# Extra idle fills on the Pool queue among the paced gathers and scatters

A Trainium2 kernel in raw Bass, reviewed for correctness before it was run.

## The reference

~~~python
import numpy as np
import jax
import jax.numpy as jnp
def _softmax(x, axis=-1):
    return jax.nn.softmax(x, axis=axis)
def _gelu(x):
    return jax.nn.gelu(x, approximate=True)
def _silu(x):
    return jax.nn.silu(x)
def _sigmoid(x):
    return jax.nn.sigmoid(x)
def _layernorm(x, axis=-1, eps=1e-05):
    m = jnp.mean(x, axis=axis, keepdims=True)
    v = jnp.var(x, axis=axis, keepdims=True)
    return (x - m) / jnp.sqrt(v + eps)
def _scatter_add(tgt, idx, src, axis=0):
    return tgt.at[idx].add(src)
def _segment_sum(src, seg, n):
    return jax.ops.segment_sum(src, seg, n)
kernel_name = 'mk_prb_d1_jaxref_r8_b5fa3d'
def setup_inputs(seed: int=0):
    np.random.seed(seed)
    _w = jnp.asarray
    def _L0_attn_setup():
        import jax, jax.numpy as jnp
        import numpy as np
        import math
        D = 256
        K = 64
        NUM_HEADS = 32
        HEAD_DIM = K // NUM_HEADS
        SPARSITY = 0.1
        LN_EPS = 1e-05
        key = jax.random.key(seed)
        ks = jax.random.split(key, 12)
        B, S = (1, 128)
        sc = 0.02
        inp = {'x': jax.random.normal(ks[0], (B, S, D), dtype=jnp.float32), 'gamma': jnp.ones((D,), jnp.float32), 'beta': jnp.zeros((D,), jnp.float32), 'W1': jax.random.normal(ks[1], (128, D), jnp.float32) * sc, 'b1': jnp.zeros((128,), jnp.float32), 'W2': jax.random.normal(ks[2], (64, 128), jnp.float32) * sc, 'b2': jnp.zeros((64,), jnp.float32), 'W3': jax.random.normal(ks[3], (1, 64), jnp.float32) * sc, 'b3': jnp.zeros((1,), jnp.float32), 'Wqkv': jax.random.normal(ks[4], (3 * K, D), jnp.float32) * sc, 'bqkv': jnp.zeros((3 * K,), jnp.float32), 'Wout': jax.random.normal(ks[5], (D, K), jnp.float32) * sc, 'bout': jnp.zeros((D,), jnp.float32)}
        return inp
    _L0_attn_in = _L0_attn_setup()
    def _L0_ffn_setup():
        import jax, jax.numpy as jnp
        import numpy as np
        B, S, D = (4, 512, 256)
        E, K, I, J = (8, 2, 176, 704)
        CAP_FACTOR = 1.25
        STD = 0.02
        def _moe_routed(x_flat, router, w_up_gate, w_down):
            T, d = x_flat.shape
            logits = jnp.einsum('td,de->te', x_flat, router)
            topk_logits, sel = jax.lax.top_k(logits, K)
            cw = jax.nn.softmax(topk_logits, axis=-1).astype(x_flat.dtype)
            C = int(np.ceil(T * K / E * CAP_FACTOR))
            e_flat = sel.reshape(-1)
            oh = jax.nn.one_hot(e_flat, E, dtype=jnp.int32)
            pos_all = jnp.cumsum(oh, axis=0) - oh
            pos = jnp.take_along_axis(pos_all, e_flat[:, None], axis=1)[:, 0]
            valid = pos < C
            safe_pos = jnp.where(valid, pos, C)
            tok = jnp.repeat(jnp.arange(T), K)
            buf = jnp.zeros((E, C, d), x_flat.dtype).at[e_flat, safe_pos].set(x_flat[tok], mode='drop')
            gate_up = jnp.einsum('ecd,edm->ecm', buf, w_up_gate)
            gate, up = jnp.split(gate_up, [I], axis=-1)
            h = jax.nn.silu(gate) * up
            out_buf = jnp.einsum('eci,eid->ecd', h, w_down)
            gathered = out_buf[e_flat, jnp.minimum(safe_pos, C - 1)]
            gathered = gathered * valid[:, None].astype(x_flat.dtype)
            w = cw.reshape(-1)
            y = jnp.zeros((T, d), x_flat.dtype).at[tok].add(w[:, None] * gathered)
            return y
        def _shared_mlp(x_flat, shared_w_up_gate, shared_w_down):
            gu = jnp.einsum('td,dm->tm', x_flat, shared_w_up_gate)
            gate, up = jnp.split(gu, [J], axis=-1)
            return jnp.einsum('tm,md->td', jax.nn.silu(gate) * up, shared_w_down)
        key = jax.random.key(seed)
        kx, kr, ku, kd, ksu, ksd = jax.random.split(key, 6)
        x = jax.random.normal(kx, (B, S, D), dtype=jnp.float32)
        router = STD * jax.random.truncated_normal(kr, -3, 3, (D, E), dtype=jnp.float32)
        w_up_gate = STD * jax.random.truncated_normal(ku, -3, 3, (E, D, 2 * I), dtype=jnp.float32)
        w_down = STD * jax.random.truncated_normal(kd, -3, 3, (E, I, D), dtype=jnp.float32)
        shared_w_up_gate = STD * jax.random.truncated_normal(ksu, -3, 3, (D, 2 * J), dtype=jnp.float32)
        shared_w_down = STD * jax.random.truncated_normal(ksd, -3, 3, (J, D), dtype=jnp.float32)
        return {'x': x, 'router': router, 'w_up_gate': w_up_gate, 'w_down': w_down, 'shared_w_up_gate': shared_w_up_gate, 'shared_w_down': shared_w_down}
    _L0_ffn_in = _L0_ffn_setup()
    _d = {'L0_attn_x': _L0_attn_in['x'], 'L0_attn_gamma': _L0_attn_in['gamma'], 'L0_attn_beta': _L0_attn_in['beta'], 'L0_attn_W1': _L0_attn_in['W1'], 'L0_attn_b1': _L0_attn_in['b1'], 'L0_attn_W2': _L0_attn_in['W2'], 'L0_attn_b2': _L0_attn_in['b2'], 'L0_attn_W3': _L0_attn_in['W3'], 'L0_attn_b3': _L0_attn_in['b3'], 'L0_attn_Wqkv': _L0_attn_in['Wqkv'], 'L0_attn_bqkv': _L0_attn_in['bqkv'], 'L0_attn_Wout': _L0_attn_in['Wout'], 'L0_attn_bout': _L0_attn_in['bout'], 'L0_ffn_router': _L0_ffn_in['router'], 'L0_ffn_w_up_gate': _L0_ffn_in['w_up_gate'], 'L0_ffn_w_down': _L0_ffn_in['w_down'], 'L0_ffn_shared_w_up_gate': _L0_ffn_in['shared_w_up_gate'], 'L0_ffn_shared_w_down': _L0_ffn_in['shared_w_down']}
    _x0 = _d['L0_attn_x']
    _d['L0_attn_x'] = jax.random.normal(jax.random.fold_in(jax.random.key(seed), 1), (16, 256, 256), dtype=_x0.dtype)
    del _x0
    return _d
def reference(L0_attn_x, L0_attn_gamma, L0_attn_beta, L0_attn_W1, L0_attn_b1, L0_attn_W2, L0_attn_b2, L0_attn_W3, L0_attn_b3, L0_attn_Wqkv, L0_attn_bqkv, L0_attn_Wout, L0_attn_bout, L0_ffn_router, L0_ffn_w_up_gate, L0_ffn_w_down, L0_ffn_shared_w_up_gate, L0_ffn_shared_w_down):
    def _L0_attn_ref(x, gamma, beta, W1, b1, W2, b2, W3, b3, Wqkv, bqkv, Wout, bout):
        import jax, jax.numpy as jnp
        import numpy as np
        import math
        D = 256
        K = 64
        NUM_HEADS = 32
        HEAD_DIM = K // NUM_HEADS
        SPARSITY = 0.1
        LN_EPS = 1e-05
        B, S, d = x.shape
        mu = jnp.mean(x, -1, keepdims=True)
        var = jnp.var(x, -1, keepdims=True)
        xn = (x - mu) * jax.lax.rsqrt(var + LN_EPS) * gamma + beta
        h = jnp.einsum('bsd,fd->bsf', xn, W1)
        pair = jax.nn.relu(h[:, :, None, :] - h[:, None, :, :] + b1)
        pair = jax.nn.relu(jnp.einsum('bijf,gf->bijg', pair, W2) + b2)
        sim = jnp.einsum('bijg,og->bijo', pair, W3)[..., 0] + b3[0]
        diag = jnp.arange(S)
        sim = sim.at[:, diag, diag].set(0.0)
        k_sparse = max(1, int(S * SPARSITY))
        _, top_idx = jax.lax.top_k(sim, k_sparse)
        mask = jnp.full((B, S, S), -jnp.inf, dtype=x.dtype)
        bidx = jnp.arange(B)[:, None, None]
        iidx = jnp.arange(S)[None, :, None]
        mask = mask.at[bidx, iidx, top_idx].set(0.0)
        qkv = jnp.einsum('bsd,ed->bse', xn, Wqkv) + bqkv
        q, k, v = jnp.split(qkv, 3, axis=-1)
        def heads(t):
            return t.reshape(B, S, NUM_HEADS, HEAD_DIM).transpose(0, 2, 1, 3)
        q, k, v = (heads(q), heads(k), heads(v))
        scores = jnp.einsum('bhid,bhjd->bhij', q, k) / math.sqrt(HEAD_DIM)
        scores = scores + mask[:, None, :, :]
        attn = jax.nn.softmax(scores, axis=-1)
        ao = jnp.einsum('bhij,bhjd->bhid', attn, v)
        ao = ao.transpose(0, 2, 1, 3).reshape(B, S, K)
        out = jnp.einsum('bsk,dk->bsd', ao, Wout) + bout
        return x + out
    def _L0_ffn_ref(x, router, w_up_gate, w_down, shared_w_up_gate, shared_w_down):
        import jax, jax.numpy as jnp
        import numpy as np
        B, S, D = (4, 512, 256)
        E, K, I, J = (8, 2, 176, 704)
        CAP_FACTOR = 1.25
        STD = 0.02
        def _moe_routed(x_flat, router, w_up_gate, w_down):
            T, d = x_flat.shape
            logits = jnp.einsum('td,de->te', x_flat, router)
            topk_logits, sel = jax.lax.top_k(logits, K)
            cw = jax.nn.softmax(topk_logits, axis=-1).astype(x_flat.dtype)
            C = int(np.ceil(T * K / E * CAP_FACTOR))
            e_flat = sel.reshape(-1)
            oh = jax.nn.one_hot(e_flat, E, dtype=jnp.int32)
            pos_all = jnp.cumsum(oh, axis=0) - oh
            pos = jnp.take_along_axis(pos_all, e_flat[:, None], axis=1)[:, 0]
            valid = pos < C
            safe_pos = jnp.where(valid, pos, C)
            tok = jnp.repeat(jnp.arange(T), K)
            buf = jnp.zeros((E, C, d), x_flat.dtype).at[e_flat, safe_pos].set(x_flat[tok], mode='drop')
            gate_up = jnp.einsum('ecd,edm->ecm', buf, w_up_gate)
            gate, up = jnp.split(gate_up, [I], axis=-1)
            h = jax.nn.silu(gate) * up
            out_buf = jnp.einsum('eci,eid->ecd', h, w_down)
            gathered = out_buf[e_flat, jnp.minimum(safe_pos, C - 1)]
            gathered = gathered * valid[:, None].astype(x_flat.dtype)
            w = cw.reshape(-1)
            y = jnp.zeros((T, d), x_flat.dtype).at[tok].add(w[:, None] * gathered)
            return y
        def _shared_mlp(x_flat, shared_w_up_gate, shared_w_down):
            gu = jnp.einsum('td,dm->tm', x_flat, shared_w_up_gate)
            gate, up = jnp.split(gu, [J], axis=-1)
            return jnp.einsum('tm,md->td', jax.nn.silu(gate) * up, shared_w_down)
        b, s, d = x.shape
        x_flat = x.reshape(b * s, d)
        routed = _moe_routed(x_flat, router, w_up_gate, w_down)
        shared = _shared_mlp(x_flat, shared_w_up_gate, shared_w_down)
        return (routed + shared).reshape(b, s, d)
    x = L0_attn_x
    xn = _layernorm(x, axis=-1)
    x = x + _L0_attn_ref(xn, L0_attn_gamma, L0_attn_beta, L0_attn_W1, L0_attn_b1, L0_attn_W2, L0_attn_b2, L0_attn_W3, L0_attn_b3, L0_attn_Wqkv, L0_attn_bqkv, L0_attn_Wout, L0_attn_bout) + _L0_ffn_ref(xn, L0_ffn_router, L0_ffn_w_up_gate, L0_ffn_w_down, L0_ffn_shared_w_up_gate, L0_ffn_shared_w_down)
    return x
_drawn_inputs = setup_inputs
def setup_inputs(seed=0):
    import zlib
    import numpy as np
    out = dict(_drawn_inputs(seed))
    spreads = {'L0_attn_gamma': (1.0, 0.6),
     'L0_attn_beta': (0.0, 0.8),
     'L0_attn_b1': (0.0, 0.8),
     'L0_attn_b2': (0.0, 0.8),
     'L0_attn_bqkv': (0.0, 0.8),
     'L0_attn_bout': (0.0, 0.734)}
    factors = {'L0_attn_W1': 8.0,
     'L0_attn_W2': 8.0,
     'L0_attn_W3': 8.0,
     'L0_attn_Wqkv': 8.0,
     'L0_attn_Wout': 5.594,
     'L0_ffn_router': 8.0,
     'L0_ffn_w_up_gate': 8.0,
     'L0_ffn_w_down': 8.0,
     'L0_ffn_shared_w_up_gate': 4.22,
     'L0_ffn_shared_w_down': 4.214}
    for name, (base, spread) in spreads.items():
        noise = np.random.default_rng([zlib.crc32(name.encode()), seed]).standard_normal(out[name].shape)
        drawn = base * np.exp(spread * noise) if base else spread * noise
        out[name] = jnp.asarray(drawn.astype(out[name].dtype))
    for name, factor in factors.items():
        out[name] = (out[name] * factor).astype(out[name].dtype)
    return out
~~~

## The kernel before

This version passed the check below.

Parts that the change does not touch are left out, as marked.

~~~python
import concourse.bass as bass
from concourse import mybir
from contextlib import ExitStack
def lsn_attention_moe_block(
    nc: bass.Bass,
    x_d: bass.AP,
    gamma_d: bass.AP,
    beta_d: bass.AP,
    w1t_d: bass.AP,
    b1_d: bass.AP,
    w2t_d: bass.AP,
    b2_d: bass.AP,
    w3_d: bass.AP,
    b3_d: bass.AP,
    wqkvt_d: bass.AP,
    bqkv_d: bass.AP,
    woutt_d: bass.AP,
    bout_d: bass.AP,
    router_d: bass.AP,
    wug_d: bass.AP,
    wdn_d: bass.AP,
    swug_d: bass.AP,
    swdn_d: bass.AP,
    out_d: bass.AP,
):
    f32 = mybir.dt.float32
    u32 = mybir.dt.uint32
    f32r = mybir.dt.float32r
    ALU = mybir.AluOpType
    ACT = mybir.ActivationFunctionType
    AX = mybir.AxisListType.X
    ds = bass.ds
    P = 128
    NB, S, D = x_d.shape
    DC = D // P
    NT = NB * S // P
    HALVES = S // P
    F1, G2 = w2t_d.shape
    KD = woutt_d.shape[0]
    HEADS, HD = 32, KD // 32
    TOPK = max(1, int(S * 0.1))
    ROUNDS = (TOPK + 7) // 8
    EPS = 1e-5
    SCALE = float(HD) ** -0.5
    E = router_d.shape[1]
    TOKENS = NB * S
    CAP = -(-TOKENS * 2 * 5 // (E * 4))
    SLOTS = E * CAP
    I = wdn_d.shape[1]
    TAIL = 64
    IM = I - TAIL
    J = swdn_d.shape[0]
    JC = (J - TAIL) // P
    LOWEST = -3.0e38
    UNIT = 4
    STEP_ROWS = 2 * UNIT
    STEPS = P // STEP_ROWS
    BSTEPS = HALVES * STEPS
    R1 = 4
    R2 = 8
    L3_BEHIND = 4
    NPE = CAP // P
    GPE = NPE // 2
    GB = 2 * GPE
    CT = 4
    NCH = NT // CT
    BEHIND = 3
    XE = 4
    IDLE = 1200
    RING = 4
    AHEAD = 2
    x_t = x_d.rearrange("b (h p) d -> p (b h) d", p=P)
    out_t = out_d.rearrange("b (h p) d -> p (b h) d", p=P)
    kv_dram = nc.dram_tensor("kv_rows", (TOKENS, 2 * KD), f32, kind="Internal").ap()
    slot_dram = nc.dram_tensor("slot_inputs", (SLOTS, D), f32, kind="Internal").ap()
    xn_dram = nc.dram_tensor("xn_rows", (P, TOKENS // P, D), f32, kind="Internal").ap()
    yslot_dram = nc.dram_tensor("slot_outputs", (SLOTS, D), f32, kind="Internal").ap()
    ctx = ExitStack()
    with ctx:
        def sb(name, shape, dt=f32):
            return ctx.enter_context(nc.sbuf_tensor(name, shape, dt))
        def sem(name):
            return ctx.enter_context(nc.semaphore(name))
        xT1 = sb("xT1", [P, DC, TOKENS])
        qao = sb("qao", [P, NT, KD])
        router = sb("router", [P, DC, E])
        w2t = sb("w2t", [F1, G2])
        w3win = sb("w3win", [2 * G2, 64])
        gamma = sb("gamma", [P, DC])
        beta = sb("beta", [P, DC])
        b1 = sb("b1", [F1, 1])
        b2 = sb("b2", [2 * G2, 1])
        b3 = sb("b3", [P, 1])
        bout = sb("bout", [P, D])
        ident = sb("ident", [P, P])
        earlier = sb("earlier", [P, P])
        ones = sb("ones", [P, P])
        iota8 = sb("iota8", [P, E])
        batch_row = sb("batch_row", [P, NB])
        route_w = sb("route_w", [P, NT, 2])
        slot_get = sb("slot_get", [P, NT, 2], u32)
        slot_put = sb("slot_put", [P, NT * 2], u32)
        ARENA = 39584
        arena = sb("arena", [P, ARENA])
        arena_at = nc.sbuf_base - 4 * ARENA
        taken = [0]
        def halves(name, n, *dims):
            pair = []
            for half in ("high", "low"):
                pair.append(nc.alloc_sbuf_tensor_at(f"{name}_{half}", [P, *dims], f32r, offset=arena_at + 4 * taken[0]))
                part(n)
            return pair
        def under(n, *dims):
            taken[0] -= n
            return part(n, *dims)
        def part(n, *dims):
            at = taken[0]
            taken[0] = at + n
            assert taken[0] <= ARENA
            view = arena[:, at:at + n]
            if len(dims) == 1:
                return view.rearrange("p (a b) -> p a b", a=dims[0])
            if len(dims) == 2:
                return view.rearrange("p (a b c) -> p a b c", a=dims[0], b=dims[1])
            return view
        h_both = part(2 * TOKENS, 2)
        hneg, hb = (h_both[:, k:k + 1, :].rearrange("p o n -> p (o n)") for k in range(2))
        rows_base = taken[0]
        r1 = part(R1 * STEP_ROWS * S, R1, STEP_ROWS)
        taken[0] += 4096
        attn_base = taken[0]
        kvg = part(2 * TOPK * 2 * KD, 2, TOPK)
        prod_at = taken[0]
        prod = part(TOPK * KD, TOPK)
        taken[0] = prod_at
        pve = part(TOPK * (KD + HEADS), TOPK)
        sc = part(TOPK * HEADS, TOPK)
        z1 = part(S)
        z_both = part(HALVES * S, HALVES)
        z0, z_late = (z_both[:, h:h + 1, :].rearrange("p o n -> p (o n)") for h in range(HALVES))
        h_now = [part(2 * S, 2), sb("h_now1", [P, 2, S])[:, :, :]]
        hneg_now, hb_now = ([h[:, k:k + 1, :].rearrange("p o n -> p (o n)") for h in h_now] for k in range(2))
        pair_end = taken[0]
        KEPT = ARENA - NT * D
        assert pair_end <= KEPT
        taken[0] = KEPT
        xn1 = part(NT * D, NT)
        taken[0] = KEPT
        r2 = part(R2 * 2 * 512, R2)
        top8 = sb("top8", [P, ROUNDS, 8])
        idx8 = sb("idx8", [P, ROUNDS, 8], u32)
        gidx = sb("gidx", [P, 2, ROUNDS * 8], u32)
        smax = sb("smax", [P, HEADS])
        srec = sb("srec", [P, HEADS])
        off_diag = sb("off_diag", [P, HALVES, S])
        taken[0] = rows_base + R1 * STEP_ROWS * S
        kvs = part(HALVES * 2 * KD, HALVES)
        zeros = part(SLOTS // P * D // NB)
        idle_cols = part(IDLE)
        assert taken[0] <= attn_base
        taken[0] = attn_base
        w1t = part(DC * F1, DC)
        wqkvt = part(DC * 3 * KD, DC)
        bqkv = part(3 * KD)
        xn1s = part(HALVES * D, HALVES)
        xn2s = part(HALVES * D, HALVES)
        xT1s = part(DC * S, DC)
        xn2T = part(DC * S, DC)
        stats = part(2 * HALVES * 6, 2, HALVES)
        mv = part(2 * HALVES * 2, 2, HALVES)
        veps = part(2 * HALVES, 2)
        rstd = part(2 * HALVES, 2)
        neg_half = part(HALVES)
        assert taken[0] <= attn_base + TOPK * 2 * KD
        FIRST_PUT = 9
        early_rows = []
        taken[0] = attn_base
        for i in range(FIRST_PUT):
            if i == TOPK * 2 * KD // (HALVES * D):
                taken[0] = prod_at
            early_rows.append(part(HALVES * D, HALVES))
        assert taken[0] <= prod_at + TOPK * (KD + 2 * HEADS)
        taken[0] = attn_base + TOPK * 2 * KD
        logits = part(NT * E, NT)
        best = part(NT * E, NT)
        besti = part(NT * E, NT).bitcast(u32)
        expert = part(NT * 2, NT)
        dlog = part(NT)
        edlog = part(NT)
        eden = part(NT)
        hot = [part(NT * E, NT) for _ in range(2)]
        hots = part(NT * E, NT)
        filled = part(NT * E, NT)
        base = part(NT * E, NT)
        hotpos = [part(NT * E, NT) for _ in range(2)]
        pos = part(NT * 2, NT)
        posc = part(NT * 2, NT)
        slotf = part(NT * 2, NT)
        over = part(NT * 2, NT)
        valid = part(NT * 2, NT)
        assert taken[0] <= attn_base + 2 * TOPK * 2 * KD
        taken[0] = 0
        xe = [part(2 * D, 2) for _ in range(XE)]
        wug_r, wdn_r, wug, wdn = [], [], [], []
        for i in range(2):
            wug_r.append(halves(f"wug{i}", DC * 2 * I, DC, 2 * I))
            wug.append(under(DC * 2 * I, DC))
            wdn_r.append(halves(f"wdn{i}", 2 * D, 2, D))
            wdn.append(under(2 * D, 2))
        assert taken[0] <= 2 * TOKENS
        xTe_r = [halves(f"xTe{i}", DC * 256, DC, 256) for i in range(AHEAD + 1)]
        sge = [part(2 * 256, 2) for _ in range(2)]
        hTe_r = [halves(f"hTe{i}", 2 * 256, 2, 256) for i in range(BEHIND)]
        oute = [part(2 * D, 2) for _ in range(2)]
        experts_end = taken[0]
        swdn_r = halves("swdn", (JC + 1) * D, JC + 1, D)
        swdn = under((JC + 1) * D, JC + 1)
        assert taken[0] <= attn_base
        taken[0] = KEPT
        swug_r = halves("swug", DC * 2 * J, DC, 2 * J)
        swug = under(DC * 2 * J, DC)
        xT_r = [halves("xT0", DC * 512, DC, 512)]
        taken[0] = 0
        resid = part(CT * D, CT)
        xnb = part(CT * D, CT)
        hTs_r = [halves(f"hTs{i}", 512, 512) for i in range(RING)]
        xT_r.append(halves("xT1", DC * 512, DC, 512))
        ys = [part(CT * 2 * D, CT, 2) for _ in range(2)]
        fin = [part(CT * D, CT) for _ in range(2)]
        assert taken[0] <= experts_end
        xstage = sb("xstage", [P, HALVES, D])
        istage = sb("istage", [P, HALVES * 2], u32)
        sgs = [xstage[:, :, :].rearrange("p h d -> p (h d)"), off_diag[:, :, :].rearrange("p h s -> p (h s)")]
        sge.append(xstage[:, :, :])
        ps = ctx.enter_context(nc.psum_tensor("ps", [P, 8, 512], f32))
        ps_t1 = ps[:, 0, :].rearrange("p (c s) -> p c s", c=DC)
        ps_t2 = ps[:, 1, :].rearrange("p (c s) -> p c s", c=DC)
        ps_h = ps[:, 2, 0:S]
        ps_qkv = ps[:, 3, :].rearrange("p (h n) -> p h n", h=HALVES)
        ps_logit = ps[:, 4, 0:HALVES * E].rearrange("p (h n) -> p h n", h=HALVES)
# ... lines 241 to 340 left out
        START = 1
        started = [*ln_step, logits_ready, logits_saved, t1_ready, t2_ready, xT1s_ready, xn2T_ready, h_saved, qkv_ready, qkv_saved, kv_stored,
                   xT1_kept]
        FIRST_CONSTS, LATE_CONSTS = 16 * (5 + 2 * DC), 16 * 7
        LN = [3 * HALVES + 2, 3 * HALVES + 1]
        TS = 3 * ROUNDS - 1
        FOLDS = (12, 6, 3, 2, 1)
        SUBBED, PV_DONE = 4, 5
        AS = PV_DONE + len(FOLDS) + 2
        MADE = 11 + HALVES
        ROWS_AHEAD = 2
        LAG = 3
        GATHER_AT = 9
        PREP = 2 * CT
        SM = JC + 1
        SLOTS_S = NCH * SM
        GROUPS = BSTEPS // 2
        COPY, MOVE = 17, 20
# ... lines 359 to 364 left out
        UG_HIGH = {GPE * e - 3: e for e in range(1, E)}
        UG_LOW = {GPE * e - 2: e for e in range(1, E)}
        DN_HIGH = {GPE * e: e for e in range(1, E)}
        DN_LOW = {GPE * e + 1: e for e in range(1, E)}
        ALL = GB * (E // 2)
        EXP_AT = 0
        SWUG_HIGH, SWUG_LOW = {29: 0, 31: 1}, {32: 0, 34: 1}
        SWDN_HIGH, SWDN_LOW = 34, 37
        EXP_GROUP = {5: NT - 4, 25: NT - 3}
        TOKENS_HIGH, TOKENS_LOW = 36, 38
        EXP_SLOT = {10: NT - 2, 33: NT - 1}
# ... lines 376 to 385 left out
            return ps[0:KD, 3, :]
        def ps_out(n, tiles=1):
            return ps[:, 4 + n:4 + n + tiles, 0:D]
        block = ctx.enter_context(nc.Block())
        @block.sync
        def _(sp):
            def load_x(b):
                sp.dma_start(xn1[:, ds(b * HALVES, HALVES), :], x_t[:, ds(b * HALVES, HALVES), :]).then_inc(x_loaded, 16)
            def load_const(dst, src, done):
                sp.dma_start(dst, src).then_inc(done, 16)
            load_x(0)
            for s in started:
                sp.sem_inc(s, START)
            load_const(router[:, :, :], router_d.rearrange("(c p) f -> p c f", p=P), first_loaded)
            load_const(w1t[:, :, :], w1t_d.rearrange("(c p) f -> p c f", p=P), first_loaded)
            for c in range(DC):
                load_const(gamma[:, c:c + 1], gamma_d[c * P:(c + 1) * P].rearrange("(p o) -> p o", o=1), first_loaded)
            for c in range(DC):
                load_const(beta[:, c:c + 1], beta_d[c * P:(c + 1) * P].rearrange("(p o) -> p o", o=1), first_loaded)
            sp.wait_ge(x_loaded, 16)
            load_x(1)
            load_const(wqkvt[:, :, :], wqkvt_d.rearrange("(c p) f -> p c f", p=P), first_loaded)
            load_const(b1[:, :], b1_d.rearrange("(p o) -> p o", o=1), first_loaded)
            load_const(bqkv[:, :], bqkv_d.partition_broadcast(P), first_loaded)
            load_const(w2t[:, :], w2t_d, late_loaded)
            sp.wait_ge(x_loaded, 32)
            load_x(2)
            load_const(b2[0:G2, :], b2_d.rearrange("(p o) -> p o", o=1), late_loaded)
            load_const(b2[G2:2 * G2, :], b2_d.rearrange("(p o) -> p o", o=1), late_loaded)
            load_const(b3[:, :], b3_d.partition_broadcast(P), late_loaded)
            load_const(bout[:, :], bout_d.partition_broadcast(P), late_loaded)
            sp.wait_ge(made, 1)
            load_const(w3win[0:G2, 32:33], w3_d.rearrange("o g -> g o"), late_loaded)
            load_const(w3win[G2:2 * G2, 33:34], w3_d.rearrange("o g -> g o"), late_loaded)
            LOADS = 4
            sp.wait_ge(x_loaded, 48)
            load_x(3)
            sp.wait_ge(made, 2)
            zv = slot_dram.rearrange("(k p n) d -> p k (n d)", k=NB, p=P)
            def store_batch(b):
                sp.dma_start(zv[:, ds(b, 1), :].rearrange("p k n -> p (k n)"), zeros).then_inc(slots_zeroed, 16)
                sp.wait_ge(ln_step[0], START + (b + 1) * LN[0])
                sp.dma_start(xn_dram[:, ds(b * HALVES, HALVES), :], xn1[:, ds(b * HALVES, HALVES), :]).then_inc(xn_spilled, 16)
                sp.wait_ge(qkv_saved, START + b * 2 + 2)
                sp.dma_start(kv_dram[ds(b * S, S), :].rearrange("(h p) n -> p h n", p=P), kvs)\
                  .then_inc(kv_stored, 16)
            with sp.Fori(0, NB - LOADS) as b:
                sp.wait_ge(x_loaded, b * 16 + 16 * LOADS)
                load_x(b + LOADS)
                store_batch(b)
            with sp.Fori(NB - LOADS, NB) as b:
                store_batch(b)
            sp.wait_ge(route_done, 1)
            sp.wait_ge(xn_spilled, 16 * NB)
            for i in range(FIRST_PUT):
                sp.dma_start(early_rows[i], xn_dram[:, i * HALVES:(i + 1) * HALVES, :]).then_inc(early_staged[i], 16)
            def stage(i):
                sp.dma_start(xstage[:, 0, :], xn_dram[:, ds(i + FIRST_PUT * HALVES, 1), :].rearrange("p o d -> p (o d)")).then_inc(staged, 16)
                sp.dma_start(istage[:, 0:2], slot_put[:, ds((i + FIRST_PUT * HALVES) * 2, 2)]).then_inc(staged, 16)
            stage(0)
            with sp.Fori(1, NT - FIRST_PUT * HALVES) as i:
                sp.wait_ge(scattered, i * 32 + 16 * 2 * HALVES * FIRST_PUT)
                stage(i)
            sp.wait_ge(batch_copied, NB)
            def expert_rows(dram, g):
                return dram[ds(g // GPE * CAP, CAP), :].rearrange("(p n) d -> p n d", p=P)[:, 2 * (g % GPE):2 * (g % GPE) + 2, :]
            def load_gate_up(e):
                sp.dma_start(wug[e % 2], wug_d[ds(e, 1), :, :].rearrange("o (c p) m -> p (o c) m", p=P)).then_inc(wug_loaded[e % 2], 16)
            def load_down(e):
                raw = wdn[e % 2]
                sp.dma_start(raw[0:IM, 0, :], wdn_d[ds(e, 1), 0:IM, :].rearrange("o p d -> p (o d)"))\
                  .then_inc(wdn_loaded[e % 2], 16)
                sp.dma_start(raw[TAIL:2 * TAIL, 1, :], wdn_d[ds(e, 1), IM:I, :].rearrange("o p d -> p (o d)"))\
                  .then_inc(wdn_loaded[e % 2], 16)
            def load_slots(g):
                sp.dma_start(xe[g % XE], expert_rows(slot_dram, g)).then_inc(xe_loaded[g % XE], 16)
            def store_group(g):
                sp.wait_ge(down_copied, g + 1)
                sp.dma_start(expert_rows(yslot_dram, g), oute[g % 2]).then_inc(y_stored[g % 2], 16)
            for e in range(2):
                load_gate_up(e)
                load_down(e)
            sp.wait_ge(scattered, 16 * 2 * NT)
            for g in range(XE):
                load_slots(g)
            SPLIT = 4
            SWUG_LOAD = 5
            SWDN_LOAD = SWUG_LOAD + 2 * DC * SPLIT
            WIDTH = 2 * J // SPLIT
            def load_shared_gate_up(c, j):
                sp.dma_start(swug[:, c, j * WIDTH:(j + 1) * WIDTH], swug_d[c * P:(c + 1) * P, j * WIDTH:(j + 1) * WIDTH])\
                  .then_inc(swug_loaded, 16)
            def load_shared_down(m):
                if m < JC:
                    sp.dma_start(swdn[:, m, :], swdn_d[m * P:(m + 1) * P, :]).then_inc(swdn_loaded, 16)
                else:
                    sp.dma_start(swdn[0:KD, JC, :], woutt_d).then_inc(swdn_loaded, 16)
                    sp.dma_start(swdn[KD:KD + TAIL, JC, :], swdn_d[JC * P:J, :]).then_inc(swdn_loaded, 16)
            for g in range(ALL):
                if g + XE < ALL:
                    sp.wait_ge(xt_done, g + 1)
                    load_slots(g + XE)
                if g >= BEHIND:
                    store_group(g - BEHIND)
                if g == SWUG_LOAD:
                    sp.wait_ge(l3_done, NB * GROUPS)
                if SWUG_LOAD <= g < SWDN_LOAD and (g - SWUG_LOAD) % 2 == 0:
                    load_shared_gate_up(*divmod((g - SWUG_LOAD) // 2, SPLIT))
                if SWDN_LOAD <= g <= SWDN_LOAD + JC:
                    load_shared_down(g - SWDN_LOAD)
                if g % GPE == GPE - 1 and g // GPE + 2 < E:
                    sp.wait_ge(gu_done, g + 1)
                    load_gate_up(g // GPE + 2)
                if g % GPE == BEHIND - 1 and 0 < g // GPE < E - 1:
                    sp.wait_ge(down_done, g - BEHIND + 1)
                    load_down(g // GPE + 1)
            def load_resid(c):
                if c:
                    sp.wait_ge(resid_ready, 2 * c - 1)
                sp.dma_start(resid, x_t[:, c * CT:(c + 1) * CT, :]).then_inc(resid_loaded, 16)
                sp.dma_start(xnb, xn_dram[:, c * CT:(c + 1) * CT, :]).then_inc(resid_loaded, 16)
            def store_output(c, b):
                if c < NCH - 1:
                    sp.wait_ge(prep_step, c * PREP + (b + 1) * CT)
                else:
                    sp.wait_ge(out_ready, b + 1)
                sp.dma_start(out_t[:, c * CT + 2 * b:c * CT + 2 * b + 2, :], fin[c % 2][:, 2 * b:2 * b + 2, :]).then_inc(out_stored[c % 2], 16)
            sp.wait_ge(xt_done, ALL)
            load_resid(0)
            for g in range(ALL - BEHIND, ALL):
                store_group(g)
            for c in range(NCH):
                if c + 1 < NCH:
                    load_resid(c + 1)
                for b in range(2):
                    store_output(c, b)
            for i in range(2):
                sp.wait_ge(out_stored[i], 32 * (NCH // 2))
        @block.gpsimd
        def _(pool):
            nc.gpsimd.memset(w3win[:, :], 0.0).then_inc(made, 1)
            nc.gpsimd.memset(zeros, 0.0).then_inc(made, 1)
            nc.gpsimd.memset(ident[:, :], 0.0).then_inc(made, 1)
            nc.gpsimd.memset(earlier[:, :], 1.0).then_inc(made, 1)
            nc.gpsimd.memset(ones[:, :], 1.0).then_inc(made, 1)
            nc.gpsimd.memset(neg_half, -0.5).then_inc(made, 1)
            nc.gpsimd.memset(off_diag[:, :, :], 1.0).then_inc(made, 1)
            pool.wait_ge(made, 7)
            nc.gpsimd.affine_select(out=ident[:, :], in_=ident[:, :], compare_op=ALU.not_equal, fill=1.0, base=0,
                                    pattern=[[-1, P]], channel_multiplier=1).then_inc(made, 1)
            nc.gpsimd.affine_select(out=earlier[:, :], in_=earlier[:, :], compare_op=ALU.is_gt, fill=0.0, base=0,
                                    pattern=[[1, P]], channel_multiplier=-1).then_inc(made, 1)
            nc.gpsimd.iota(iota8[:, :], pattern=[[1, E]], base=0, channel_multiplier=0,
                           allow_small_or_imprecise_dtypes=True).then_inc(made, 1)
            nc.gpsimd.iota(batch_row[:, :], pattern=[[S, NB]], base=0, channel_multiplier=0,
                           allow_small_or_imprecise_dtypes=True).then_inc(made, 1)
            for h in range(HALVES):
                nc.gpsimd.affine_select(out=off_diag[:, h, :], in_=off_diag[:, h, :], compare_op=ALU.not_equal, fill=0.0,
                                        base=P * h, pattern=[[-1, S]], channel_multiplier=1).then_inc(made, 1)
            def inverse_root(b, r):
                pool.wait_ge(ln_step[r], START + b * LN[r] + (2 * HALVES + 1))
                nc.gpsimd.tensor_tensor(rstd[:, r, :], veps[:, r, :], neg_half, ALU.pow).then_inc(rstd_ready[r], 1)
            inverse_root(0, 0)
            with pool.Fori(0, NB - 1) as b:
                inverse_root(b + 1, 0)
                inverse_root(b, 1)
            inverse_root(NB - 1, 1)
            pool.wait_ge(kv_stored, START + 16 * NB)
            pool.wait_ge(slots_zeroed, 16 * NB)
            def pace(b, op):
                if op % EVERY == 0:
                    wait_alone(pool, "pool", l2_done, b * BSTEPS + (BSTEPS + GATHER_AT + op * BSTEPS // ROW))
            def rest(count):
                nc.gpsimd.memset(idle_cols, 0.0).then_inc(rested, 1)
                wait_alone(pool, "pool", rested, count)
            def put(rows, slots):
                pool.indirect_dma_start(out=slot_dram, out_offset=bass.IndirectOffsetOnAxis(ap=slots, axis=0), in_=rows, in_offset=None,
                                        bounds_check=SLOTS - 1, oob_is_err=False).then_inc(scattered, 16)
            def scatter_early(i):
                wait_alone(pool, "pool", early_staged[i], 16)
                for h in range(HALVES):
                    for k in range(2):
                        n = (i * HALVES + h) * 2 + k
                        put(early_rows[i][:, h, :], slot_put[:, n:n + 1])
                    rest(i * HALVES + h + 1)
            def scatter_tile(b):
                wait_alone(pool, "pool", staged, b * 32 + 32)
                for k in range(2):
                    pace(b, TOPK + k)
                    put(xstage[:, 0, :], istage[:, k:k + 1])
            held = {}
            def hold(what, count):
                if count > held.get(what.name, 0):
                    held[what.name] = count
                    wait_alone(pool, "pool", what, count)
            def gather_turn(t, r):
                if t == NT - 4:
                    return l2_done, NB * BSTEPS - BSTEPS + GATHER_AT + r * (BSTEPS - GATHER_AT) // TOPK
                if t == NT - 1 and r >= IN_GROUPS:
                    return sgu_done, 1 + (r - IN_GROUPS) // 2
                return gu_done, GATHER_GROUP[t] + r * 5 // 8
            def gather_tile(b, h, first, paced, rows=range(TOPK)):
                t = b * HALVES + h
                wait_alone(pool, "pool", idx_ready, t + 1)
                if not first:
                    wait_alone(pool, "pool", attn_step, (t - 2) * AS + PV_DONE)
                for r in rows:
                    if r and r < paced:
                        pace(b, h * (ROW - TOPK) + r)
                    if r >= paced and t >= NT - 4:
                        hold(*gather_turn(t, r))
                    pool.indirect_dma_start(
                        out=kvg[:, h, r, :], out_offset=None, in_=kv_dram,
                        in_offset=bass.IndirectOffsetOnAxis(ap=gidx[:, h, r:r + 1], axis=0)).then_inc(gathered[h], 16)
            def split_expert(parts, loaded, count, done):
                pool.wait_ge(loaded, count)
                for i, (raw, high, low) in enumerate(parts):
                    nc.gpsimd.tensor_copy(high, raw).then_inc(we_high[0], 1)
                    wait_alone(pool, "pool", we_high[0], done + (i + 1))
                    nc.gpsimd.tensor_tensor(low, raw, high.bitcast(f32), ALU.subtract).then_inc(we_low[0], 1)
                    wait_alone(pool, "pool", we_low[0], done + (i + 1))
            def zero_pads():
                pool.wait_ge(l2_done, NB * BSTEPS)
                for high, low in (*wdn_r, *hTe_r):
                    nc.gpsimd.memset(high[0:TAIL, 1, :].bitcast(f32), 0.0).then_inc(pads_zeroed, 1)
                    nc.gpsimd.memset(low[0:TAIL, 1, :].bitcast(f32), 0.0).then_inc(pads_zeroed, 1)
            def add_residual(c):
                pool.wait_ge(resid_loaded, (c + 1) * 32)
                if c == 0:
                    pool.wait_ge(down_done, ALL)
                if c >= 2:
                    pool.wait_ge(out_stored[c % 2], c // 2 * 32)
                if 2 <= c < NCH - 1:
                    hold(sgu_done, c * SM + 4)
                nc.gpsimd.tensor_tensor(fin[c % 2], resid, xnb, ALU.add).then_inc(resid_ready, 1)
                pool.wait_ge(resid_ready, 2 * c + 1)
                nc.gpsimd.tensor_tensor(fin[c % 2], fin[c % 2], bout[:, :].unsqueeze(1).to_broadcast([P, CT, D]), ALU.add)\
                    .then_inc(resid_ready, 1)
            GATHER_GROUP = {NT - 3: 0, NT - 2: 16, NT - 1: 32}
            IN_GROUPS = 13
            EVERY = 1
            ROW = HALVES * TOPK + 2
            for i in range(FIRST_PUT):
                scatter_early(i)
            wait_alone(pool, "pool", scattered, 16 * 2 * HALVES * FIRST_PUT)
            gather_tile(0, 0, True, TOPK)
            scatter_tile(0)
            gather_tile(0, 1, True, TOPK)
            with pool.Fori(1, NB - 2) as b:
                gather_tile(b, 0, False, TOPK)
                scatter_tile(b)
                gather_tile(b, 1, False, TOPK)
            gather_tile(NB - 2, 0, False, 0)
            wait_alone(pool, "pool", gathered[0], (NB - 1) * (16 * TOPK))
            split_expert(expert_gate_up(0), wug_loaded[0], 16, 0)
            split_expert(expert_down(0), wdn_loaded[0], 32, 1)
            zero_pads()
            gather_tile(NB - 2, 1, False, 0)
            gather_tile(NB - 1, 0, False, 0)
            gather_tile(NB - 1, 1, False, 0, range(IN_GROUPS + 4))
            add_residual(0)
            gather_tile(NB - 1, 1, False, 0, range(IN_GROUPS + 4, TOPK))
            def output_turn(c, i):
                if c == 0:
                    return 4 + i * 3 // 4
                return (10, 15, 20, 25, 30, 36, 42)[c - 1] + i * 5 // 8
            def gather_outputs(c):
                if c == 0:
                    pool.wait_ge(down_done, ALL)
                    pool.wait_ge(y_stored[0], 16 * ALL // 2)
                    pool.wait_ge(y_stored[1], 16 * ALL // 2)
                if c >= 2:
                    pool.wait_ge(prep_step, (c - 1) * PREP)
                for n in range(CT):
                    for k in range(2):
                        hold(sgu_done, output_turn(c, 2 * n + k))
                        pool.indirect_dma_start(
                            out=ys[c % 2][:, n, k, :], out_offset=None, in_=yslot_dram,
                            in_offset=bass.IndirectOffsetOnAxis(ap=slot_get[:, c * CT + n, k:k + 1], axis=0))\
                            .then_inc(ys_gathered[c % 2][n // 2], 16)
            for c in range(NCH):
                if c:
                    add_residual(c)
                gather_outputs(c)
        @block.tensor
        def _(pe):
            pe.wait_ge(made, MADE)
            def transpose_first(b):
                pe.wait_ge(ln_step[0], START + b * LN[0] + (LN[0] - 1))
                pe.wait_ge(xT1_kept, START + b)
                for h in range(HALVES):
                    for c in range(DC):
                        last = nc.tensor.transpose(ps_t1[:, c, h * P:(h + 1) * P], xn1s[:, h, c * P:(c + 1) * P], ident[:, :])
                last.then_inc(t1_ready, 1)
            def router_logits(b):
                pe.wait_ge(xT1s_ready, START + b + 1)
                pe.wait_ge(logits_saved, START + b)
                for h in range(HALVES):
                    for c in range(DC):
                        last = nc.tensor.matmul(ps_logit[:, h, :], xT1s[:, c, h * P:(h + 1) * P], router[:, c, :],
                                                start=(c == 0), stop=(c == DC - 1))
                last.then_inc(logits_ready, 1)
            def transpose_second(b):
                pe.wait_ge(ln_step[1], START + b * LN[1] + LN[1])
                pe.wait_ge(xn2T_ready, START + b * DC)
                for h in range(HALVES):
                    for c in range(DC):
                        last = nc.tensor.transpose(ps_t2[:, c, h * P:(h + 1) * P], xn2s[:, h, c * P:(c + 1) * P], ident[:, :])
                last.then_inc(t2_ready, 1)
            def project(b):
                pe.wait_ge(xn2T_ready, START + b * DC + DC)
                pe.wait_ge(h_saved, START + b * 2)
                for c in range(DC):
                    last = nc.tensor.matmul(ps_h, w1t[:, c, :], xn2T[:, c, :], start=(c == 0), stop=(c == DC - 1))
                last.then_inc(h_ready, 1)
                pe.wait_ge(qkv_saved, START + b * 2)
                for h in range(HALVES):
                    for c in range(DC):
                        last = nc.tensor.matmul(ps_qkv[:, h, 0:3 * KD], xn2T[:, c, h * P:(h + 1) * P], wqkvt[:, c, :],
                                                start=(c == 0), stop=(c == DC - 1))
                last.then_inc(qkv_ready, 1)
            transpose_first(0)
            pe.wait_ge(first_loaded, FIRST_CONSTS)
            router_logits(0)
            with pe.Fori(0, NB - 1) as b:
                transpose_first(b + 1)
                transpose_second(b)
                router_logits(b + 1)
                project(b)
            transpose_second(NB - 1)
            project(NB - 1)
            pe.wait_ge(xT1_kept, START + NB)
            pe.wait_ge(late_loaded, LATE_CONSTS)
            def count_choices():
                pe.wait_ge(hot_ready, 1)
                hv = hots.rearrange("p t e -> p (t e)")
                nc.tensor.matmul(ps[:, 7, 0:NT * E], earlier[:, :], hv, start=True, stop=True)
                nc.tensor.matmul(ps[:, 7, NT * E:2 * NT * E], ones[:, :], hv, start=True, stop=True).then_inc(counts_ready, 1)
            def layer2(n):
                pe.wait_ge(r1_dve, n + 1)
                pe.wait_ge(r1_act, n + 1)
# ... lines 727 to 1037 left out
        def _(dve):
# ... lines 1039 to 1113 left out
            ROUTED = NT // 4
# ... lines 1115 to 1223 left out
            TAKE, TOP = 5, 6
# ... lines 1225 to 1311 left out
            TOPK_AT = {5: (NT - 2, 0), 12: (NT - 2, 1), 14: (NT - 2, 2), 15: (NT - 2, 3), 17: (NT - 1, 0), 25: (NT - 1, 1), 30: (NT - 1, 2, 3)}
            ATTENTION_AT = {g: (t, i) for t, groups in ((NT - 4, (0, 1, 2, 4, 9, 10, 12, 14)), (NT - 3, (19, 20, 22, 24, 27, 29, 35, 39)))
                            for i, g in enumerate(groups)}
            ATTENTION_SLOT = {q: (t, i) for t, slots in ((NT - 2, (0, 1, 6, 7, 12, 13, 18, 19)), (NT - 1, (24, 25, 30, 31, 36, 37, 42, 43)))
                              for i, q in enumerate(slots)}
            WEIGH_SLOT = {(NCH - 1) * SM + 3: (NCH - 2, (0, 1)), (NCH - 1) * SM + 4: (NCH - 2, (2, 3)), (NCH - 1) * SM + JC: (NCH - 1, (0, 1))}
# ... lines 1318 to 1424 left out
_PRE = "L0_attn_"
_INS = [("L0_attn_x", False), ("L0_attn_gamma", False), ("L0_attn_beta", False), ("L0_attn_W1", True), ("L0_attn_b1", False),
# ... lines 1427 to 1430 left out
_OUTS = [((16, 256, 256), "float32")]
def kernel(**inputs):
# ... lines 1433 to 1438 left out
    for name, transposed in _INS:
# ... lines 1440 to 1448 left out
        args.append(nc.dram_tensor(f"in_{name}_dram", a.shape, _mybir.dt.from_np(a.dtype), kind="ExternalInput").ap())
    for i, (shape, dtype) in enumerate(_OUTS):
        dt = _mybir.dt.from_np(_np.dtype(dtype))
        args.append(nc.dram_tensor(f"out_{i}_dram", shape, dt, kind="ExternalOutput").ap())
# ... lines 1453 to 1457 left out
~~~

## The change

The change spreads out the Pool engine's indirect DMAs during the attention phase. Before every fourth paced operation, `pace` issues a short 400-column memset into the idle scratch already used by `rest`, then does its usual wait on `l2_done`. The scratch holds no data that is needed at that time, so the results should not change. Only the spacing of the descriptor work on Pool is meant to move.

~~~diff
--- before.py
+++ after.py
@@ -66,8 +66,9 @@
     NCH = NT // CT
     BEHIND = 3
     XE = 4
     IDLE = 1200
+    NAP = 400
     RING = 4
     AHEAD = 2
     x_t = x_d.rearrange("b (h p) d -> p (b h) d", p=P)
     out_t = out_d.rearrange("b (h p) d -> p (b h) d", p=P)
@@ -552,8 +553,10 @@
             inverse_root(NB - 1, 1)
             pool.wait_ge(kv_stored, START + 16 * NB)
             pool.wait_ge(slots_zeroed, 16 * NB)
             def pace(b, op):
+                if op % 4 == 0:
+                    nc.gpsimd.memset(idle_cols[:, 0:NAP], 0.0)
                 if op % EVERY == 0:
                     wait_alone(pool, "pool", l2_done, b * BSTEPS + (BSTEPS + GATHER_AT + op * BSTEPS // ROW))
             def rest(count):
                 nc.gpsimd.memset(idle_cols, 0.0).then_inc(rested, 1)
~~~

## The check

The check is the build for the chip, then a run in the instruction-level simulator with its race detector on. The run must end, and the outputs must be finite and agree with the reference within bounds. The ways it can end:

A. it passes
B. a data race: two accesses to the same memory (SBUF, PSUM or DRAM) that nothing orders, a PSUM bank conflict among them
C. a semaphore race: a wait that different increments can meet, or an increment or clear that is not ordered with a wait and can change what the wait sees
D. deadlock or hang: instructions wait on each other for ever, whether the build finds the cycle, the simulator stops, or the run times out
E. NaN or inf turns up in an output or on the way
F. wrong values: finite, but they differ from the reference by more than the check allows
G. a read of memory that was never written or still holds another tile's data, or an access out of bounds
H. the build refuses the kernel: no space, an operand or instruction that the hardware rules do not allow, or a check of the builder such as low-precision accumulation
I. the chip stops the program with an error

## The review, before the run

**What runs.** `pace` is called for r = 1..24 of each paced tile and for ops 25 and 26 in `scatter_tile`.
- With h = 0 the naps fall at ops 4, 8, ..., 24. With h = 1 the op is 27 + r, so they fall at 28, 32, ..., 48. The scatter ops give none.
- That is 12 naps per batch. Batches 0 to 13 are paced, and `gather_tile(NB - 2, ...)` onwards passes `paced` 0. The total is 168 memsets, all on `idle_cols[:, 0:400]`.

**Where the bytes lie.**
- `rows_base` is 8192 and `r1` ends at 16384. `kvs` then reaches 16640, `zeros` 17920 and `idle_cols` 19120. The nap covers 17920..18320.
- `kvs` and `zeros` are not touched, and `attn_base` is 20480. In the paced phase no visible live buffer is overwritten.
- The expert layout puts `experts_end` at 15104 and `swdn_r` at 15104..18176. Its low half, which is also the raw `swdn`, is 16640..18176. Chunk `JC` is 17920..18176, inside the nap's range.

**Nap against the `swdn` load.**
- SP loads that chunk at g = 26, after `sp.wait_ge(l3_done, NB * GROUPS)` and many `xt_done` waits. The last nap is in batch 13, so the values are safe in time.
- The nap carries no `then_inc`, so no semaphore states its completion directly. The first later Pool compute increment is `we_high[0]` in `split_expert`.
- The order holds only if a later Pool completion implies the earlier ones. The accepted code suggests this: `sp.wait_ge(made, 1)` relies on back-to-back Pool memsets completing in order. This pair is probably ordered.

**Nap against nap.**
- Each nap writes the same 400 columns as the one before. Only indirect DMAs and waits on `l2_done`, `idx_ready`, `attn_step` and `staged` stand between them.
- None of those is raised by a nap. `gathered` and `scattered` count DMA data, not the memset. Across 168 writes, no wait shows that the previous one finished.
- The older user of this scratch did it differently: `nc.gpsimd.memset(idle_cols, 0.0).then_inc(rested, 1)`, followed by `wait_alone(pool, "pool", rested, count)`. Each of those fills is closed before the next.
- The Trainium skill's GPSIMD Engine Reference says that Pool instructions in sequence are not a barrier between the Q7 cores, and that an instruction's completion gates only what waits on its semaphore. On the chip, equal writes by the same core to its own partitions would be harmless. A detector that orders accesses by semaphores would still report a write-after-write here.
- If the detector exempts same-engine writes, the kernel passes. The visible code has no Pool precedent for an unwaited rewrite of SBUF.

**First nap against `rest`.** The last `rest` is closed by its `rested` wait before `gather_tile(0, 0, True, TOPK)` starts. Safe.

**Counts and deadlock.** No wait or increment is added or moved. `rested`, `l2_done`, `gathered` and `scattered` keep their values. The naps only delay Pool, and no peer waits on them. Safe.

**Build.** `NAP` is 400, below `IDLE` 1200. `op` is a Python integer inside `Fori`, so the test resolves at trace time. Slicing an arena view is done elsewhere, and fp32 memset on Pool is already used. Safe.

**Numerics and uninitialised reads.** Nothing reads `idle_cols`. Chunk `JC` of `swdn` is filled across all 128 partitions (64 from `woutt_d`, 64 from `swdn_d`) after the naps. Safe.

**Port contention.** VectorE and Pool may block each other on the shared port. That changes timing only.

**Least trust.** `nc.gpsimd.memset(idle_cols[:, 0:NAP], 0.0)`: it rewrites the same bytes in a loop with neither an increment nor a wait.

Chances: A 0.38, B 0.54, C 0.02, D 0.02, E 0.005, F 0.015, G 0.005, H 0.01, I 0.005.

Forecast: B.

## The result

The version failed with a data race.

~~~text
RaceCondition: Single-core race (core 0)
WRITE(arena) without proper synchronization with prior op WRITE(arena) which is Pool instruction #109, but this WRITE is only synchronized with Pool instructions through #104.
Prior Instruction I-786 :  PL Memset out=[dt.float32@arena_set+17920:[[39584, 128], [1, 400]]] mode=Const constant=0 
Current Instruction I-807 :  PL Memset out=[dt.float32@arena_set+17920:[[39584, 128], [1, 400]]] mode=Const constant=0 
~~~

## The repair

A later version passed the same check. Against the failing version:

~~~diff
--- before.py
+++ after.py
@@ -549,19 +549,20 @@
             inverse_root(0, 0)
             with pool.Fori(0, NB - 1) as b:
                 inverse_root(b + 1, 0)
                 inverse_root(b, 1)
             inverse_root(NB - 1, 1)
             pool.wait_ge(kv_stored, START + 16 * NB)
             pool.wait_ge(slots_zeroed, 16 * NB)
             def pace(b, op):
                 if op % 4 == 0:
-                    nc.gpsimd.memset(idle_cols[:, 0:NAP], 0.0)
+                    wait_alone(pool, "pool", rested, b * NAPS + (FIRST_PUT * HALVES + op // 4 - 1))
+                    nc.gpsimd.memset(idle_cols[:, 0:NAP], 0.0).then_inc(rested, 1)
                 if op % EVERY == 0:
                     wait_alone(pool, "pool", l2_done, b * BSTEPS + (BSTEPS + GATHER_AT + op * BSTEPS // ROW))
             def rest(count):
                 nc.gpsimd.memset(idle_cols, 0.0).then_inc(rested, 1)
                 wait_alone(pool, "pool", rested, count)
             def put(rows, slots):
                 pool.indirect_dma_start(out=slot_dram, out_offset=bass.IndirectOffsetOnAxis(ap=slots, axis=0), in_=rows, in_offset=None,
                                         bounds_check=SLOTS - 1, oob_is_err=False).then_inc(scattered, 16)
             def scatter_early(i):
@@ -621,18 +622,19 @@
                 if 2 <= c < NCH - 1:
                     hold(sgu_done, c * SM + 4)
                 nc.gpsimd.tensor_tensor(fin[c % 2], resid, xnb, ALU.add).then_inc(resid_ready, 1)
                 pool.wait_ge(resid_ready, 2 * c + 1)
                 nc.gpsimd.tensor_tensor(fin[c % 2], fin[c % 2], bout[:, :].unsqueeze(1).to_broadcast([P, CT, D]), ALU.add)\
                     .then_inc(resid_ready, 1)
             GATHER_GROUP = {NT - 3: 0, NT - 2: 16, NT - 1: 32}
             IN_GROUPS = 13
             EVERY = 1
+            NAPS = 12
             ROW = HALVES * TOPK + 2
             for i in range(FIRST_PUT):
                 scatter_early(i)
             wait_alone(pool, "pool", scattered, 16 * 2 * HALVES * FIRST_PUT)
             gather_tile(0, 0, True, TOPK)
             scatter_tile(0)
             gather_tile(0, 1, True, TOPK)
             with pool.Fori(1, NB - 2) as b:
                 gather_tile(b, 0, False, TOPK)
~~~

## Which parts matter

Each of these was run through the same check:

- only the part of the repair at lines 630 to 630 (from `ROW = HALVES * TOPK + 2`) of the failing version: failed with a data race, as before

## Why

**The fault.** The change adds one memset to `pace`:

`nc.gpsimd.memset(idle_cols[:, 0:NAP], 0.0)`

It has no `then_inc`, and no wait before it asks whether the previous such fill has finished. It runs when `op % 4 == 0`. `TOPK` is 25 and `ROW` is 52, so the ops are 4, 8, ..., 24 for h = 0 and 28, 32, ..., 48 for h = 1. The scatter ops 25 and 26 give none. That makes 12 fills of the same 400 columns in each paced batch.

The offset identifies the lines. `idle_cols` starts at arena column 17920, and the message names two Pool memsets at `arena_set+17920` with pattern `[1, 400]`. Both ends of the race are naps. A `rest` fill would show 1200 columns.

**Why nothing orders them.** Between two naps Pool issues indirect DMAs and waits on `l2_done`, `idx_ready`, `attn_step` and `staged`. The DMAs raise `gathered` and `scattered`, which count DMA completions. In the paced phase no Pool compute instruction shown raises any semaphore, so no compute increment can tell another engine that a nap has ended. The tool says this directly: the later write is synchronised only through Pool instruction #104, and the earlier write is #109. Program order on Pool is not accepted as ordering.

**The repair.** Each nap now carries `.then_inc(rested, 1)`. Before it stands `wait_alone(pool, "pool", rested, b * NAPS + (FIRST_PUT * HALVES + op // 4 - 1))`. The counts work out:
- The `rest` calls leave `rested` at 9 * 2 = 18. The first nap, b = 0 and op 4, waits for 18.
- Op 8 waits for 19, and op 24 for 23. Six naps have then run, giving 24.
- Op 28 waits for 18 + 7 - 1 = 24, and op 48 for 29. The batch ends at 30.
- Batch 1, op 4, waits for 12 + 18 = 30.

Every nap waits for exactly the fills before it, over 14 batches and 168 naps. The final value is 186.

`NAPS = 12` only supplies the stride per batch. Run alone, that part of the repair failed with the same race, so the wait and the increment in `pace` do the work. The two were not run apart. By reading, the wait without the increment would stop at the second nap, which needs 19 when only 18 can arrive. The increment without the wait would leave the pair unordered. Neither was run.

**Cure or silence.** The semaphore gives real ordering, so the race is removed and not hidden from the tool. The data did not need it: both fills write 0.0, and nothing shown reads `idle_cols` during this phase.

**Not settled.** The message does not say which naps I-786 and I-807 are, nor which instruction is #104. The gap of five fits the last `rest` fill, closed by its `rested` wait, then four gathers and the first nap, but how the tool numbers instructions is not shown. In the repaired version nothing shown waits for 186, so the last nap has no wait of its own before the `swdn` load reuses column 17920. That version passes, so the checker accepts that order. The later waits on `we_high`, raised by later Pool instructions, are the likely reason, but no run isolates them.

## On a chip

Probably only the checker objects. The GPSIMD Engine Reference in the Trainium skill says that core k serves its own 16 partitions and starts the next instruction when its share of the last is done, so each core repeats its own fill in turn. In the code both fills write the same zero, to scratch that nothing shown reads at that time; no chip run is shown.

## The review in hindsight

The review forecast B and named the line and the pair. The deciding step was "Nap against nap": it listed what stands between two fills, saw that "`gathered` and `scattered` count DMA data, not the memset", and compared the line with `rest`, where each fill is closed by a wait on `rested`.

It left 0.38 on passing because of "If the detector exempts same-engine writes". Printed code gave some weight against that, though the instructions below also read the bytes they rewrite, so they do not settle a pure rewrite. `add_residual` rewrites `fin[c % 2]` on Pool and puts `pool.wait_ge(resid_ready, 2 * c + 1)` between the two Pool instructions. The in-place `affine_select` calls likewise follow `pool.wait_ge(made, 7)`, which waits for Pool's own memsets.

The step "None of those is raised by a nap" was slightly short, because order can also arrive through another engine. It closes once one notes that no Pool compute instruction shown in the paced phase raises any semaphore at all.

## What to carry to other kernels

When a filler or delay instruction off TensorE writes scratch repeatedly, treat it as a real write: check that the next waits for a count that covers it, or that an explicit drain stands between them, even on the same engine and even when the values are equal. A wait on another engine's progress or on a DMA's count does not by itself show that a Pool compute instruction has finished; check whether that progress itself waited on an increment that covers the instruction. When such a fill joins an existing semaphore, recompute the counts from the value the earlier users leave, with the number of fills per trip as the stride.
